# A change to a kernel

A Trainium2 kernel in raw Bass. Each change is traced through the code before it is run; then its result is given, and at the end why.

## The inputs

From the reference program:

~~~python
kernel_name = 'mk_decoder_preln_d2_seqx_r8_1fea44'
~~~

The reference program's inputs, by name, type and shape:

~~~text
x: float32 [4, 256, 256]
ctx_1024: float32 [4, 256, 128]
L0_attn_Wq: float32 [256, 256]
L0_attn_Wk: float32 [64, 256]
L0_attn_Wv: float32 [64, 256]
L0_attn_Wo: float32 [256, 256]
L0_xattn_in_proj_w: float32 [256, 128]
L0_xattn_conv_w: float32 [256, 1, 4]
L0_xattn_conv_b: float32 [256]
L0_xattn_x_proj_w: float32 [40, 256]
L0_xattn_dt_proj_w: float32 [256, 8]
L0_xattn_dt_proj_b: float32 [256]
L0_xattn_A_log: float32 [256, 16]
L0_xattn_D: float32 [256]
L0_ffn_gate_w: float32 [704, 256]
L0_ffn_up_w: float32 [704, 256]
L0_ffn_down_w: float32 [256, 704]
L0_ffn_gate_s: float32 [704]
L0_ffn_up_s: float32 [704]
L0_ffn_down_s: float32 [256]
L1_attn_w_qkv: float32 [3072, 256]
L1_attn_w_o: float32 [256, 2048]
L1_attn_qn_g: float32 [128]
L1_attn_qn_b: float32 [128]
L1_attn_kn_g: float32 [128]
L1_attn_kn_b: float32 [128]
L1_xattn_in_proj_w: float32 [256, 128]
L1_xattn_conv_w: float32 [256, 4]
L1_xattn_conv_b: float32 [256]
L1_xattn_x_proj_w: float32 [40, 256]
L1_xattn_dt_proj_w: float32 [256, 8]
L1_xattn_dt_proj_b: float32 [256]
L1_xattn_A_log: float32 [256, 16]
L1_xattn_D: float32 [256]
L1_ffn_Wr: float32 [32, 256]
L1_ffn_br: float32 [32]
L1_ffn_W1: float32 [32, 128, 256]
L1_ffn_W2: float32 [32, 256, 128]
L1_ffn_Ws1: float32 [256, 256]
L1_ffn_Ws2: float32 [256, 256]
~~~

## The kernel

This version passes the check below. Parts that the changes do not touch are left out, as marked.

~~~python
from contextlib import ExitStack
import concourse.bass as bass
import numpy as np
# ... lines 4 to 9 stand in the diff
AX = mybir.AxisListType
P = 128
B, S, HID = 4, 256, 256
T = B * S
NT = T // P
HC = HID // P
DM, DI, DS, DC, DR = 128, 256, 16, 4, 8
DT = DI // P
# ... lines 18 to 25 left out
NI = (INTER + P - 1) // P
# ... lines 27 to 29 left out
E, G, KG, K, M, SH = 32, 8, 4, 6, 128, 256
# ... lines 31 to 33 left out
WRING = 4
# ... lines 35 to 37 left out
PK_DB = PK_CB + DT
# ... lines 39 to 41 left out
C_ON_DVE = {0: [n for n in range(DS) if n % 3 != 1], 1: [n for n in range(DS) if n % 3 == 1]}
# ... lines 43 to 47 left out
class Chain:
# ... lines 49 to 54 left out
    def wait(self, mark=None):
        self.eng.wait_ge(self.sem, self.n if mark is None else mark)
    def link(self, ins):
        self.step(ins)
        self.wait()
def build(nc, io, out):
    ctx = ExitStack()
    with ctx:
        def sb(name, shape, dt=F32):
            return ctx.enter_context(nc.sbuf_tensor(name, shape, dt))
        def sem(name):
            return ctx.enter_context(nc.semaphore(name))
        X = sb("X", [P, NT, HID])
        H = sb("H", [P, NT, HID])
        hT = sb("hT", [P, HC, T])
        ctxp = sb("ctxp", [P, B, S + DC - 1])
        pkb = sb("pkb", [P, PK_N])
        pk = [pkb, pkb]
# ... lines 73 to 78 stand in the diff
        U = ACC
# ... lines 80 to 85 stand in the diff
        identb = sb("identb", [P, P], BF16)
        mask0 = sb("mask0", [P, W0 + P], BF16)
        mask1 = sb("mask1", [P, 3 * P], BF16)
        tabs = sb("tabs", [P, 6, 2, D1])
# ... lines 90 to 94 left out
        ones1 = sb("ones1", [1, P])
        WA = sb("WA", [P, H1 * HID])
        WGU = WA[:, 0:HC * 2 * INTER].rearrange("p (c n) -> p c n", c=HC)
        WO1 = WA[:, 0:H1 * HID].rearrange("p (h n) -> p h n", h=H1)
        fsc = sb("fsc", [P, 3, NI])
        dsc = sb("dsc", [P, HID])
        WB = sb("WB", [P, HC, NQ1 + 2 * NK1])
        WQKV0 = WB[:, 0, 0:HC * NQKV0].rearrange("p (c n) -> p c n", c=HC)
        WO0 = WB[:, 0, HC * NQKV0:HC * NQKV0 + HC * HID].rearrange("p (c n) -> p c n", c=HC)
# ... lines 104 to 110 stand in the diff
        def ar(k0, n):
            return arena[:, int(k0 * kb):int(k0 * kb) + n]
        Q0 = ar(0, NT * NQKV0).rearrange("p (t n) -> p t n", t=NT)
        RA = ar(12, NT * NQK0).rearrange("p (t n) -> p t n", t=NT)
        RB = ar(22, NT * NQK0).rearrange("p (t n) -> p t n", t=NT)
        SQ0 = ar(12, NT * NQKV0)
        K40 = ar(12, NT * KV0 * P).rearrange("p (t g n) -> p t g n", t=NT, g=KV0)
        cos0 = ar(32, 2 * NQK0).rearrange("p (h n) -> p h n", h=2)
        sin0 = ar(35, 2 * NQK0).rearrange("p (h n) -> p h n", h=2)
        qT0 = ar(32, KV0 * T).rearrange("p (g t) -> p g t", g=KV0)
        kT0 = ar(40, KV0 * T).rearrange("p (g t) -> p g t", g=KV0)
        TH0 = ar(12, REP0 * (W0 + P)).rearrange("p (r n) -> p r n", r=REP0)
        PT0 = [z.rearrange("p (r k q) -> p r k q", r=REP0, k=2) for z in (WB[:, 1, 0:REP0 * 2 * S], ar(22, REP0 * 2 * S))]
        st0 = ar(30, 4 * NT * NQKV0 // D0).rearrange("p (i n) -> p i n", i=4)
        ones32 = sb("ones32", [P, D0])
        rden0 = ar(17, S)
        aT0 = H[:].rearrange("p (g t) d -> p g (t d)", g=KV0)
        WDN = ar(40, NI * HID).rearrange("p (i n) -> p i n", i=NI)
        hid0 = ar(0, NI * T).rearrange("p (i t) -> p i t", i=NI)
# ... lines 130 to 135 left out
        JB = ar(8, 1024).rearrange("p (t n) -> p t n", t=2)
        R = ar(12, 1024).rearrange("p (t n) -> p t n", t=2)
        KT = [ar(16 + 4 * s, 1024).rearrange("p (h q) -> p h q", h=KV1) for s in range(2)]
        QT = [ar(24 + 4 * s, 1024).rearrange("p (h q) -> p h q", h=REP1) for s in range(2)]
        V1 = [ar(32 + 4 * s, 1024).rearrange("p (t n) -> p t n", t=2) for s in range(2)]
        P1 = [ar(40 + 1.5 * s, 384) for s in range(2)]
        PT1 = [ar(43 + 1.5 * s, 384) for s in range(2)]
        aT1 = [ar(46 + s, 256) for s in range(2)]
# ... lines 144 to 150 left out
        job_s = lambda j: (QT[1].rearrange("p h q -> p (h q)").rearrange("p (t n) -> p t n", t=2)) if j == 1 else SQ
        v_bank = lambda b: 0 if b else 3
        GB = [ar(4 * s, T) for s in range(WRING)]
        MR = [ar(16 + 4 * s, T) for s in range(2)]
# ... lines 155 to 160 stand in the diff
            at[0] += n
            z = arena[:, at[0] - n:at[0]]
            return z if len(shape) == 1 else z.rearrange("p (t n) -> p t n", t=shape[0])
        rS, rW, rGate = router(NT, E), router(NT, E), router(NT, E)
        rg = [router(NT * G) for i in range(6)]
        rGW, rGM = router(NT, G + 4), router(NT, G + 4)
        rMS, rME = router(NT, E + 2), router(NT, E + 2)
        rM8, rT8, rE8 = router(NT, 8), router(NT, 8), router(NT, 8)
        rsum = router(2, NT)
        ps = ctx.enter_context(nc.psum_tensor("ps", [P, 8, 512], F32))
        bc_dram = nc.dram_tensor("bc_dram", [2, DS, 2, T], F32, kind="Internal").ap()
        gate_dram = nc.dram_tensor("gate_dram", [E, T], F32, kind="Internal").ap()
        ld = {n: sem("ld_" + n) for n in ("ctx", "pk0", "pk1", "x", "ident", "masks", "rope0", "rope1", "wqkv0",
                                          "wo0", "ffn", "wdn", "wqkv1", "wo1", "shared", "route")}
        ld_bc = [sem(f"ld_bc{s}") for s in range(SB_LOADS)]
        ld_we = [sem(f"ld_we{s}") for s in range(WRING)]
        ld_gb = [sem(f"ld_gb{s}") for s in range(WRING)]
        names = """act_chain dve_chain pool_chain init lw_ready conv_mm conv_tanh u_ready xdbl_mm dt_low_copied bc_copied bc_stored
            dtpre_mm sp_abs sp_exp sp_ln delta_ready da_cols_zero da_ready dbu_ready scan_done c_dve c_pool ssm_acc
            ln_mv ln_rstd ln_h ln_tr_mm ln_tr_act ln_tr_dve qkv0_mm qkv0_copied rope0_rot rope0_sq rope0_done k4_ready tr0_mm tr0_copied
# ... lines 181 to 187 stand in the diff
        xr = io["x"].rearrange("b (h p) d -> p (b h) d", p=P)
        outr = out.rearrange("b (h p) d -> p (b h) d", p=P)
        XN_ATT0, XN_GATE0, XN_FFN, XN_ATT1, XN_GATE1 = 2, 4, 6, 10, 12
        XN = {0: 0, 1: XN_ATT0, 2: XN_GATE0, 3: XN_FFN, 4: XN_ATT1, 5: XN_GATE1}
# ... lines 192 to 195 left out
        def _(sp):
# ... lines 197 to 201 left out
            sp.dma_start(ident[:], io["ident"]).then_inc(ld["ident"], 16)
# ... lines 203 to 208 left out
            def load_bc(g):
# ... lines 210 to 214 left out
                src = bc_dram[g // DS, g % DS].rearrange("r t -> (r t)").partition_broadcast(P)
                sp.dma_start(BCb[g % SB_LOADS][:].rearrange("p r t -> p (r t)"), src).then_inc(ld_bc[g % SB_LOADS], 16)
# ... lines 217 to 222 left out
            sp.dma_start(WA[:, 0:HC * 2 * INTER], io["ffn"]).then_inc(ld["ffn"], 16)
# ... lines 224 to 231 left out
            sp.dma_start(WB[:], io["wqkv1"]).then_inc(ld["wqkv1"], 16)
# ... lines 233 to 236 left out
            for i in range(2):
                sp.dma_start(WS[i], io["we"][E + i]).then_inc(ld["shared"], 16)
            sp.dma_start(WRT, io["wrt"]).then_inc(ld["route"], 16)
            sp.dma_start(BR, io["br"]).then_inc(ld["route"], 16)
            for e in range(WRING):
                sp.dma_start(WE[e], io["we"][e]).then_inc(ld_we[e], 16)
            sp.wait_ge(s["gate_stored"], 16)
            for e in range(WRING):
# ... lines 245 to 251 stand in the diff
                sp.wait_ge(s["x_new"], XN_GATE1 + 1 + hf)
                sp.dma_start(outr[:, 4 * hf:4 * hf + 4, :], X[:, 4 * hf:4 * hf + 4, :]).then_inc(s["out_done"], 16)
            sp.wait_ge(s["out_done"], 32)
        @block.gpsimd
        def _(pool):
            gp = nc.gpsimd
            ch = Chain(pool, s["pool_chain"])
            gp.memset(mhalf[:], -0.5).then_inc(s["init"], 1)
            gp.memset(ones32[:], 1.0).then_inc(s["init"], 1)
            gp.memset(ones1[:], 1.0).then_inc(s["init"], 1)
            floor = float(np.exp(np.float32(-SOFTCAP)))
            gp.memset(PT0[0][:, :, 0, W0:S], floor).then_inc(s["pt0_fill"], 1)
            gp.memset(PT0[0][:, :, 1, 0:P], floor).then_inc(s["pt0_fill"], 1)
            pool.wait_ge(s["init"], 3)
            def ln_rstd(L):
                for hf in range(2):
                    z = slice(4 * hf, 4 * hf + 4)
                    pool.wait_ge(s["ln_mv"], NT * L + 4 * hf + 4)
                    ch.link(gp.tensor_scalar(lnve[:, z], lnmv[:, z, 1], 1e-5, None, ALU.add))
                    gp.tensor_tensor(lnrs[:, z], lnve[:, z], mhalf[:, z], ALU.pow).then_inc(s["ln_rstd"], 1)
            def zero_cols(l):
                pool.wait_ge(s["delta_ready"], l + 1)
                for slot in range(2):
                    gp.memset(dA[slot][:].rearrange("p d (b s) -> p (d b) s", b=B)[:, :, 0:1], 0.0).then_inc(s["da_cols_zero"], 1)
            def ssm_step(l, n):
# ... lines 277 to 281 left out
                else:
                    pool.wait_ge(s["scan_done"], g + 1)
                    pool.wait_ge(ld_bc[g % SB_LOADS], 16 * (g // SB_LOADS + 1))
                    gp.tensor_tensor(h[:], h[:], cb.unsqueeze(1).broadcast_to([P, DT, T]), ALU.mult).then_inc(s["c_pool"], 1)
# ... lines 286 to 290 left out
                if True:
                    gp.tensor_tensor(ACC[:], ACC[:], h[:], ALU.add).then_inc(s["ssm_acc"], 1)
# ... lines 293 to 295 left out
            gp.memset(PT0[1][:, :, 0, W0:S], floor).then_inc(s["pt0_fill"], 1)
            gp.memset(PT0[1][:, :, 1, 0:P], floor).then_inc(s["pt0_fill"], 1)
# ... lines 298 to 301 left out
            for i in range(NI):
                m = mlen(i)
                gp.tensor_tensor(WDN[0:m, i, :], WDN[0:m, i, :], dsc[0:m, :], ALU.mult).then_inc(s["wdn_ready"], 1)
# ... lines 305 to 307 left out
            for c in range(HC):
                w = WB[:, c, 0:NQ1 + NK1].rearrange("p (h d) -> p h d", d=D1)
                gp.tensor_tensor(w, w, wmean[:, c, :].unsqueeze(2).broadcast_to([P, H1 + KV1, D1]), ALU.add).then_inc(s["w1_centered"], 1)
# ... lines 311 to 316 left out
            def job(j):
                pool.wait_ge(s["job_sum"], j + 1)
                st = jst[:, j % 2]
                ch.link(gp.tensor_scalar(st[:, 1, :], st[:, 0, :], 1.0 / D1, 1e-5, ALU.mult, ALU.add))
                gp.tensor_tensor(st[:, 2, :], st[:, 1, :], mhalf[:], ALU.pow).then_inc(s["job_rstd"], 1)
                pool.wait_ge(s["job_rot"], 3 * (j + 1))
                gp.tensor_tensor(job_a(j), job_a(j), job_b(j), ALU.add).then_inc(s["job_add"], 1)
            left = DS - SSM1_IN_FFN
            for kind, a in ATT1_PLAN:
                if kind == "sum":
                    job(JOB[a])
                if kind == "scan":
# ... lines 329 to 334 stand in the diff
            ch = Chain(act, s["act_chain"])
            def conv_tanh(l, d):
                act.wait_ge(s["conv_mm"], DT * l + d + 1)
# ... lines 338 to 341 left out
                sc.activation(DEL[:, d, :], ps[:, c0:c0 + 2, :].rearrange("p a b -> p (a b)"), ACT.Tanh,
                              bias=cbh[:, d:d + 1], scale=0.5).then_inc(s["conv_tanh"], 1)
            def xdbl_copy(l):
                act.wait_ge(s["xdbl_mm"], 2 * l + 1)
                c0 = CONV_BANK[l]
                sc.copy(dA[0][0:DR, 0, :], ps[0:DR, c0:c0 + 2, :].rearrange("p a b -> p (a b)")).then_inc(s["dt_low_copied"], 1)
                act.wait_ge(s["xdbl_mm"], 2 * l + 2)
                sc.copy(dA[1][0:2 * DS, 0, :], ps[0:2 * DS, c0 + 2:c0 + 4, :].rearrange("p a b -> p (a b)")).then_inc(s["bc_copied"], 1)
                act.wait_ge(s["bc_copied"], l + 1)
                act.dma_start(bc_dram[l].rearrange("n r t -> (n r) t"), dA[1][0:2 * DS, 0, :]).then_inc(s["bc_stored"], 16)
            def softplus(l):
                for d in range(DT):
                    act.wait_ge(s["dtpre_mm"], DT * l + d + 1)
                    c0 = CONV_BANK[l] + 2 * d
                    sc.activation(hS[0][:, d, :], ps[:, c0:c0 + 2, :].rearrange("p a b -> p (a b)"), ACT.Abs,
                                  bias=pk[l][:, PK_DB + d:PK_DB + d + 1]).then_inc(s["sp_abs"], 1)
                act.wait_ge(s["sp_abs"], DT * (l + 1))
                sc.activation(hS[0][:], hS[0][:], ACT.Exp, scale=-1.0).then_inc(s["sp_exp"], 1)
            def softplus_ln(l):
                act.wait_ge(s["bc_stored"], 16 * (l + 1))
                act.wait_ge(s["sp_exp"], l + 1)
                sc.activation(dA[1][:], hS[0][:], ACT.Ln, bias=1.0).then_inc(s["sp_ln"], 1)
            def neg_a(l):
# ... lines 365 to 367 left out
                sc.activation(negA[:], pk[l][:, PK_A:PK_A + DT * DS], ACT.Exp).then_inc(s["nega_exp"], 1)
                act.wait_ge(s["nega_exp"], l + 1)
                sc.mul(negA[:], negA[:], -1.0).then_inc(s["nega_ready"], 1)
            def ssm_step(l, n):
# ... lines 372 to 378 left out
                for d in range(DT):
                    o = bands(dA[g % 2][:, d, :])[:, :, 1:S]
                    sc.activation(o, bands(DEL[:, d, :])[:, :, 1:S], ACT.Exp,
                                  scale=negA[:, d * DS + n:d * DS + n + 1]).then_inc(s["da_ready"], 1)
            def ln_tr_copy(i, halves=(0, 1)):
                for hf in halves:
                    act.wait_ge(s["ln_tr_mm"], 4 * i + 2 * hf + 1)
                    sc.copy(hT[:, 0, 512 * hf:512 * hf + 512], ps[:, TR_BANK[i][hf], :]).then_inc(s["ln_tr_act"], 1)
# ... lines 387 to 393 left out
            for t in range(NT):
                act.wait_ge(s["qkv0_mm"], t + 1)
                sc.copy(Q0[:, t, :], ps[:, 4 + t % 4, 0:NQKV0]).then_inc(s["qkv0_copied"], 1)
# ... lines 397 to 399 left out
            sc.activation(SQ0, Q0.rearrange("p t n -> p (t n)"), ACT.Square).then_inc(s["rope0_sq"], 1)
# ... lines 401 to 405 left out
            for i in range(8):
# ... lines 407 to 409 left out
                sc.copy(dst, ps[:, 4 + i % 4, :]).then_inc(s["tr0_copied"], 1)
            nstep = 2
            for u in range(B * KV0):
# ... lines 413 to 415 left out
                sc.activation(TH0, ps[:, 0:REP0, 0:W0 + P], ACT.Tanh, scale=SCORE0).then_inc(s["s0_tanh"], 1)
# ... lines 417 to 421 left out
                sc.activation(pt[:, :, 0, 0:W0], TH0[:, :, 0:W0], ACT.Exp, scale=SOFTCAP).then_inc(s["s0_exp"], 1)
                sc.activation(pt[:, :, 1, P:S], TH0[:, :, W0:W0 + P], ACT.Exp, scale=SOFTCAP).then_inc(s["s0_exp"], 1)
# ... lines 424 to 430 left out
            def gate_tanh(l):
                for hf in range(2):
                    act.wait_ge(s["ln_h"], NT * (3 * l + 1) + 4 * hf + 4)
                    sc.activation(hT[:, hf, :], H[:, 4 * hf:4 * hf + 4, :].rearrange("p a b -> p (a b)"), ACT.Tanh,
                                  scale=0.5).then_inc(s["gate_tanh"], 1)
# ... lines 436 to 441 left out
            for j in range(2 * NI):
# ... lines 443 to 447 left out
                sc.activation(fth[j % 2][0:m, :], ps[0:m, 2 * (j % 2), :], ACT.Tanh,
                              scale=fsc[0:m, 2, j // 2:j // 2 + 1]).then_inc(s["f_tanh"], 1)
# ... lines 450 to 461 left out
            def job_sq(j):
# ... lines 463 to 466 left out
                sc.activation(job_s(j), ps[:, k:k + 2, :], ACT.Square).then_inc(s["job_sq"], 1)
            def job_copy(b, i, x):
# ... lines 469 to 475 left out
                sc.copy(dst[:, 2 * x:2 * x + 2, :].rearrange("p a b -> p (a b)"), ps[:, 2, :]).then_inc(s["job_tr_copied"], 1)
            def v_copy(b):
# ... lines 478 to 481 left out
                sc.copy(V1[b % 2], ps[:, k:k + 2, :]).then_inc(s["v_copied"], 1)
# ... lines 483 to 491 left out
            def pt_copy(u):
# ... lines 493 to 495 left out
                sc.copy(PT1[u % 2], ps[:, 5, 0:3 * P]).then_inc(s["pt1_copied"], 1)
            def at_copy(u):
# ... lines 498 to 500 left out
                sc.copy(aT1[u % 2], ps[:, 6, 0:S]).then_inc(s["at1_copied"], 1)
            for kind, a in ATT1_PLAN:
# ... lines 503 to 516 left out
                    pt_copy(a)
                elif kind == "at":
                    at_copy(a)
                elif kind == "da":
# ... lines 521 to 543 stand in the diff
            ch = Chain(dve, s["dve_chain"])
            def lw(l):
                dve.wait_ge(ld[f"pk{l}"], 48 - 16 * l)
                if l:
# ... lines 548 to 552 left out
            def u_half(l):
                for d in range(DT):
                    dve.wait_ge(s["conv_tanh"], DT * l + d + 1)
                    c0 = CONV_BANK[l] + 2 * d
                    ch.step(v.tensor_scalar(DU[:, d, :], ps[:, c0:c0 + 2, :].rearrange("p a b -> p (a b)"),
                                            pk[l][:, PK_CB + d:PK_CB + d + 1], 0.5, ALU.add, ALU.mult))
                return ch.n
            def u_calc(l, mark):
                for d in range(DT):
                    ch.wait(mark - DT + 1 + d)
                    v.scalar_tensor_tensor(U[:, d, :], DEL[:, d, :], 1.0, DU[:, d, :], ALU.add, ALU.mult).then_inc(s["u_ready"], 1)
# ... lines 564 to 585 left out
            def ssm_dbu(l, n):
# ... lines 587 to 593 left out
                v.tensor_tensor(h[:], DU[:], bcb[:, 0:1, :].broadcast_to([P, DT, T]), ALU.mult).then_inc(s["dbu_ready"], 1)
            def ssm_scan(l, n):
# ... lines 596 to 600 left out
                v.tensor_tensor_scan(f(h), f(a), f(h), 0.0, ALU.mult, ALU.add).then_inc(s["scan_done"], 1)
                if n in C_ON_DVE[l]:
                    dve.wait_ge(s["scan_done"], g + 1)
                    v.tensor_tensor(h[:], h[:], bcb[:, 1:2, :].broadcast_to([P, DT, T]), ALU.mult).then_inc(s["c_dve"], 1)
# ... lines 605 to 626 left out
            def ln_tr_copy(i, hf):
                dve.wait_ge(s["ln_tr_mm"], 4 * i + 2 * hf + 2)
                v.tensor_copy(hT[:, 1, 512 * hf:512 * hf + 512], ps[:, TR_BANK[i][hf] + 1, :]).then_inc(s["ln_tr_dve"], 1)
            def residual(bank0, ready, count, hf):
                dve.wait_ge(s[ready], count)
                x = X[:, 4 * hf:4 * hf + 4, :].rearrange("p t d -> p (t d)")
                v.tensor_tensor(x, x, ps[:, bank0 + 2 * hf:bank0 + 2 * hf + 2, :].rearrange("p a b -> p (a b)"),
                                ALU.add).then_inc(s["x_new"], 1)
# ... lines 635 to 664 left out
            v.tensor_tensor(q3, q3, wide(st0[:, 0, :]), ALU.subtract).then_inc(s["rope0_rot"], 1)
# ... lines 666 to 780 left out
            def job_sum(b, i):
# ... lines 782 to 785 left out
                v.tensor_reduce(jst[:, j % 2, 0, :], job_s(j).rearrange("p t (h d) -> p (t h) d", d=D1), AX.X, ALU.add).then_inc(s["job_sum"], 1)
            def job_rope(b, i):
# ... lines 788 to 792 left out
                for t in range(2):
                    for h in range(REP1):
                        c = slice(D1 * h, D1 * h + D1)
                        v.scalar_tensor_tensor(R[:, t, c], job_a(j)[:, t, c], jst[:, j % 2, 2, REP1 * t + h:REP1 * t + h + 1],
                                               tabs[:, 3 * x + 2, t, :], ALU.mult, ALU.add).then_inc(s["job_rope"], 1)
# ... lines 798 to 810 left out
            for kind, a in ATT1_PLAN:
# ... lines 812 to 827 left out
                elif kind == "res":
                    dve.wait_ge(s["o1_mm"], H1 * (a + 1))
                    x = X[:, 2 * a:2 * a + 2, :].rearrange("p t d -> p (t d)")
                    v.tensor_tensor(x, x, ps[:, 7, :], ALU.add).then_inc(s["x_new"], 1)
            for hf in both:
                ln_stats(4, hf)
            gate(1)
            for hf in both:
# ... lines 836 to 849 stand in the diff
            ch.step(v.tensor_tensor(rg[0], col(0), col(1), ALU.max))
            ch.step(v.tensor_tensor(rg[1], col(0), col(1), ALU.min))
            ch.step(v.tensor_tensor(rg[2], col(2), col(3), ALU.max))
            ch.link(v.tensor_tensor(rg[3], col(2), col(3), ALU.min))
            ch.step(v.tensor_tensor(rg[4], rg[0], rg[2], ALU.max))
            ch.step(v.tensor_tensor(rg[5], rg[0], rg[2], ALU.min))
            ch.link(v.tensor_tensor(rg[1], rg[1], rg[3], ALU.max))
            ch.link(v.tensor_tensor(rg[1], rg[1], rg[5], ALU.max))
            ch.link(v.tensor_tensor(rGW[:, :, 0:G], rg[4].rearrange("p (t g) -> p t g", g=G),
                                    rg[1].rearrange("p (t g) -> p t g", g=G), ALU.add))
# ... lines 860 to 862 left out
            ch.link(v.tensor_copy(rT8[:, :, 0:KG], rM8[:, :, 0:KG]))
# ... lines 864 to 866 left out
            ch.link(v.tensor_scalar(rGM, rGM, -2.0, None, ALU.is_equal))
            ch.link(v.tensor_tensor(rW.rearrange("p t (g e) -> p t g e", e=EPG), rS.rearrange("p t (g e) -> p t g e", e=EPG),
                                    rGM[:, :, 0:G].unsqueeze(3).broadcast_to([P, NT, G, EPG]), ALU.mult))
            ch.link(v.tensor_copy(rMS[:, :, 0:E], rW))
            for t in range(NT):
                ch.step(v.max(rM8[:, t, :], rMS[:, t, 0:E]))
            ch.wait()
            ch.link(v.tensor_copy(rE8[:, :, 0:K], rM8[:, :, 0:K]))
# ... lines 875 to 877 left out
            ch.link(v.tensor_scalar(rME, rME, -2.0, None, ALU.is_equal))
            ch.link(v.tensor_tensor(rW, rS, rME[:, :, 0:E], ALU.mult))
            ch.link(v.tensor_reduce(rsum[:, 0, :], rW, AX.X, ALU.add))
            ch.link(v.tensor_scalar(rsum[:, 0, :], rsum[:, 0, :], 1e-20, None, ALU.add))
# ... lines 882 to 898 stand in the diff
        @block.tensor
        def _(pe):
            mm, tr = nc.tensor.matmul, nc.tensor.transpose
            def conv(l):
                pe.wait_ge(s["lw_ready"], l + 1)
                pe.wait_ge(ld["ctx"], 16)
                for d in range(DT):
                    for hf in range(2):
                        for k in range(DC):
                            last = mm(ps[:, CONV_BANK[l] + 2 * d + hf, :], LW[l][:, k, P * d:P * d + P], ctxp[:, 2 * hf:2 * hf + 2, k:k + S],
# ... lines 909 to 935 left out
            def ln_ready(i, hf):
                pe.wait_ge(s["ln_tr_act"], 2 * i + hf + 1)
                pe.wait_ge(s["ln_tr_dve"], 2 * i + hf + 1)
            conv(0)
            pe.wait_ge(ld["ident"], 16)
# ... lines 941 to 952 left out
            for i in range(8):
                g, part, hf = i // 4, (i // 2) % 2, i % 2
                pe.wait_ge(s["tr0_copied"], i - 3) if i >= 4 else pe.wait_ge(s["qkv0_copied"], NT)
                for t in range(4):
                    tile = Q0[:, 4 * hf + t, :]
                    if part == 0:
                        src = tile[:, P * g:P * g + P]
                    else:
                        pe.wait_ge(s["k4_ready"], g + 1)
                        src = K40[:, 4 * hf + t, g, :]
# ... lines 963 to 966 left out
            def s0(u):
# ... lines 968 to 972 left out
                for r in range(REP0):
# ... lines 974 to 976 left out
                    last = mm(ps[:, r, W0:W0 + P], kT0[rows, g, q0 + P:q0 + S], qT0[rows, g, q0 + P:q0 + S], start=False, stop=True,
                              skip_group_check=True)
                last.then_inc(s["s0_mm"], 1)
            def pv0(u):
                b, g = u // KV0, u % KV0
                pe.wait_ge(s["s0_exp"], 2 * (u + 1))
                pe.wait_ge(s["init"], 3)
# ... lines 984 to 1043 left out
            pe.wait_ge(s["w1_centered"], HC)
# ... lines 1045 to 1080 left out
            def s1(u):
# ... lines 1082 to 1091 left out
                mm(ps[:, 3 + p, P:3 * P], q[:, h % REP1, P:S], k[:, g, :], start=False, stop=True, skip_group_check=True).then_inc(s["s1_mm"], 1)
# ... lines 1093 to 1099 left out
            def pv1(u):
# ... lines 1101 to 1108 left out
                mm(ps[:, 6, P:S], va[:, 1, D1 * g:D1 * g + D1], PT1[u % 2][:, S:3 * P], start=False, stop=True,
                   skip_group_check=True).then_inc(s["pv1_mm"], 1)
# ... lines 1111 to 1121 left out
            for kind, a in ATT1_PLAN:
# ... lines 1123 to 1128 left out
                elif kind == "tr":
# ... lines 1130 to 1134 left out
                elif kind == "pv":
                    pv1(a)
                elif kind == "o":
                    o1(a)
# ... lines 1139 to 1196 stand in the diff
def att1_plan():
    units = B * H1
    parts = {}
    def at(slot, *p):
        parts.setdefault(slot, []).append(p)
    def rope_job(slot, b, i):
        at(slot, "proj", (b, i))
        at(slot, "sq", (b, i))
        at(slot + 1, "rot", (b, i))
        at(slot + 1, "sum", (b, i))
        at(slot + 3, "rope", (b, i))
        for x in range(2):
            at(slot + 4, "tr", (b, i, x))
            at(slot + 4, "trc", (b, i, x))
    def v_job(slot, b):
        at(slot, "v", b)
        at(slot, "vc", b)
# ... lines 1214 to 1227 left out
    ssm = []
    for n in range(SSM1_IN_FFN, DS):
        ssm += [("da", n), ("dbu", n), ("scan", n)]
    price = lambda p: cost.get(p[0], 0) * (2 if p[0] == "scan" and p[1] in C_ON_DVE[1] else 1)
    total = sum(price(p) for u in range(units) for p in parts.get(u, [])) + sum(price(p) for p in ssm)
    plan = []
    spent = 0.0
    ok = lambda q: 0 <= q < units
    for u in range(min(parts), units + 4):
        mine = parts.get(u, [])
        pick = lambda *kinds: [p for kind in kinds for p in mine if p[0] == kind]
        tr, trc = pick("tr"), pick("trc")
# ... lines 1240 to 1243 left out
        plan += tr[:1] + trc[:1]
# ... lines 1245 to 1248 left out
        if ok(u - 2):
            plan += [("pv", u - 2), ("at", u - 2)]
        if ok(u - 3):
            plan.append(("o", u - 3))
        plan += tr[1:] + trc[1:]
        plan += pick("ln1", "v", "vc", "proj")
        if ok(u - 1):
            plan += [("pt", u - 1), ("ptc", u - 1)]
# ... lines 1257 to 1263 stand in the diff
ATT1_PLAN = att1_plan()
JOB = {a: j for j, a in enumerate(a for kind, a in ATT1_PLAN if kind == "proj")}
V_AFTER = [sum(kind == "proj" for kind, a in ATT1_PLAN[:ATT1_PLAN.index(("v", b))]) for b in range(B)]
_ORDER = ["x", "ctxp", "pk0", "pk1", "dtw0", "dtw1", "ident", "identb", "mask0", "mask1", "cos0", "sin0", "rope1", "gains",
          "wqkv0", "wo0", "ffn", "wdn", "skip", "fsc", "dsc", "wqkv1", "wo1", "we", "wrt", "br"]
def _layout(i):
# ... lines 1270 to 1276 left out
    chan = lambda z: z.reshape(DT, P, -1).transpose(1, 0, 2).reshape(P, -1)
    rows = lambda z: np.broadcast_to(z.reshape(1, -1), (P, z.size))
    for l in range(2):
        q = lambda n: a[f"L{l}_xattn_{n}"]
        cw = q("conv_w").reshape(DI, DC)
        xp = q("x_proj_w")
        order = list(range(DR)) + [DR + DS * r + n for n in range(DS) for r in range(2)]
        o[f"pk{l}"] = np.concatenate([q("in_proj_w").T, rows(cw.T), chan(q("conv_b")), chan(q("dt_proj_b")),
                                      chan(q("A_log")), chan(xp[order].T)], 1)
        o[f"dtw{l}"] = q("dt_proj_w").T
    wt = lambda w: w.T.reshape(-1, P, w.shape[0]).transpose(1, 0, 2)
    o["wqkv0"] = wt(np.concatenate([a["L0_attn_Wq"], a["L0_attn_Wk"], a["L0_attn_Wv"]], 0))
    o["wo0"] = wt(a["L0_attn_Wo"])
    gu = wt(np.concatenate([a["L0_ffn_gate_w"], a["L0_ffn_up_w"]], 0)).reshape(P, -1)
    dn = np.zeros((NI * P, HID), f)
    dn[:INTER] = a["L0_ffn_down_w"].T
    o["ffn"], o["wdn"] = gu, dn.reshape(NI, P, HID).transpose(1, 0, 2)
    o["skip"] = np.stack([chan(a[f"L{l}_xattn_D"]) for l in range(2)], 1)
    sc = np.zeros((2, NI * P), f)
    sc[0, :INTER], sc[1, :INTER] = a["L0_ffn_gate_s"], a["L0_ffn_up_s"]
    o["fsc"] = sc.reshape(2, NI, P).transpose(2, 0, 1)
    o["dsc"] = rows(a["L0_ffn_down_s"])
    o["wqkv1"] = wt(a["L1_attn_w_qkv"])
    o["wo1"] = wt(a["L1_attn_w_o"])
    w1 = np.concatenate([a["L1_ffn_W1"], a["L1_ffn_Ws1"].reshape(2, M, HID)], 0)
    w2 = np.concatenate([a["L1_ffn_W2"], a["L1_ffn_Ws2"].reshape(HID, 2, M).transpose(1, 0, 2)], 0)
# ... lines 1303 to 1309 stand in the diff
    o["ident"] = np.eye(P, dtype=f)
    o["identb"] = np.eye(P).astype(bf16)
    k, qn = np.arange(P)[:, None], np.arange(W0)[None, :]
    m0 = np.where((k <= qn) & (k > qn - WIN0), 0.0, -100.0)
# ... lines 1314 to 1321 left out
    half = lambda z: z.reshape(2, P, -1).transpose(1, 0, 2)
# ... lines 1323 to 1338 left out
~~~

## The check

Each version is built for the chip and then run in the instruction-level simulator with its race detector on. The run must end, and the outputs must be finite and agree with the reference within bounds. A version can fail by a data race, a semaphore race, a deadlock, NaN or inf, wrong values, a read of memory that it has not written, or a refusal by the build. The simulator fills memory that was never written with NaN and refuses most reads of bytes that still belong to an earlier tile.

## Change 1, to the kernel above

~~~diff
--- before.py
+++ after.py
@@ -4,6 +4,7 @@
 from concourse import mybir
 F32 = mybir.dt.float32
 BF16 = mybir.dt.bfloat16
+F32R = mybir.dt.float32r
 I32 = mybir.dt.int32
 ALU = mybir.AluOpType
 ACT = mybir.ActivationFunctionType
@@ -73,6 +74,7 @@
         skip = sb("skip", [P, 2, DT])
         dtw = [sb(f"dtw{l}", [DR, DI]) for l in range(2)]
         LW = [pk[l][:, PK_CW:PK_CW + DC * DI].rearrange("p (k n) -> p k n", k=DC) for l in range(2)]
+        scan_base = nc.sbuf_base
         DEL = sb("DEL", [P, DT, T])
         DU = sb("DU", [P, DT, T])
         ACC = sb("ACC", [P, DT, T])
@@ -80,6 +82,11 @@
         dA = [sb(f"dA{s}", [P, DT, T]) for s in range(2)]
         hS = [sb(f"hS{s}", [P, DT, T]) for s in range(2)]
         BCb = [sb(f"BCb{s}", [P, 2, T]) for s in range(SB_LOADS)]
+        def split(name, place, shape):
+            return nc.alloc_sbuf_tensor_at(name, shape, F32R, offset=scan_base + place * DT * T * 4)
+        hTh, hTl = split("hTh", 0, [P, HC, T]), split("hTl", 1, [P, HC, T])
+        MHh, MHl = split("MHh", 2, [P, 2, T]), split("MHl", 3, [P, 2, T])
+        Wh, Wl = split("Wh", 4, [P, WRING, 512]), split("Wl", 5, [P, WRING, 512])
         negA = sb("negA", [P, DT * DS])
         cbh = sb("cbh", [P, DT])
         ident = sb("ident", [P, P])
@@ -104,7 +111,7 @@
         WE = [WB[:, 0, 512 * s:512 * s + 512] for s in range(WRING)]
         WS = [WB[:, 1, 512 * s:512 * s + 512] for s in range(2)]
         WRT = WB[:, 1, 1024:1024 + HC * E].rearrange("p (c e) -> p c e", c=HC)
-        BR = WB[0:1, 1, 1024 + HC * E:1024 + HC * E + E]
+        BR = WB[0:E, 1, 1024 + HC * E:1024 + HC * E + 1]
         wmean = sb("wmean", [P, HC, H1 + KV1])
         arena = sb("arena", [P, 48 * 256])
         kb = 256
@@ -155,6 +162,7 @@
         MG = [ar(24 + 4 * s, T) for s in range(2)]
         MH = [ar(32 + 4 * s, T) for s in range(2)]
         gT = ar(40, T)[0:E, :]
+        rET = ar(44, T)[0:E, :]
         at = [24 * kb]
         def router(*shape):
             n = int(np.prod(shape))
@@ -181,7 +189,8 @@
             s0_mm s0_tanh s0_exp pv0_mm at0_ready o0_mm x_new fsc_ready gate_tanh gate_y gate_mm nega_exp nega_ready pt0_fill
             f_mm f_tanh f_hid fd_mm wdn_ready w1_mean w1_centered tabs_ready job_mm job_sq job_rot job_sum job_rstd job_add job_rope
             job_tr_mm job_tr_copied v_mm v_copied s1_mm s1_max s1_exp s1_norm pt1_mm pt1_copied pv1_mm at1_copied o1_mm
-            r_mm r_exp r_gate gt_mm gt_copied gate_stored m_mm m_relu m_gated m_hid m_out out_done""".split()
+            r_bias r_mm r_exp r_tr r_sum r_gate gt_mm gt_copied gate_stored h_hi h_lo_dve h_lo_pool w_hi w_lo
+            m_mm m_relu m_sq m_gated m_hid m_hi m_lo m_out out_done""".split()
         s = {n: sem(n) for n in names}
         block = ctx.enter_context(nc.Block())
         bands = lambda a: a.rearrange("p (b s) -> p b s", b=B)
@@ -245,7 +254,8 @@
                 sp.dma_start(GB[e], gate_dram[e].partition_broadcast(P)).then_inc(ld_gb[e], 16)
             with sp.Fori(1, E // WRING, 1) as i:
                 for k in range(WRING):
-                    sp.wait_ge(s["m_out"], WRING * i + (k - WRING + 3))
+                    sp.wait_ge(s["w_lo"], WRING * i + (k - WRING + 3))
+                    sp.wait_ge(s["m_gated"], WRING * i + (k - WRING + 1))
                     sp.dma_start(WE[k], io["we"][bass.ds(WRING * i + k, 1)].rearrange("a p n -> (a p) n")).then_inc(ld_we[k], 16)
                     sp.dma_start(GB[k], gate_dram[bass.ds(WRING * i + k, 1)].rearrange("a t -> (a t)").partition_broadcast(P)).then_inc(ld_gb[k], 16)
             for hf in range(2):
@@ -329,6 +339,35 @@
                     ssm_step(1, a)
             ln_rstd(4)
             ln_rstd(5)
+            def w_low(x, src):
+                slot = x % WRING
+                gp.tensor_tensor(Wl[:, slot, :], src, Wh[:, slot, :].bitcast(F32), ALU.subtract).then_inc(s["w_lo"], 1)
+            def hid_low(p):
+                gp.tensor_tensor(MHl[:, p, :], MH[p], MHh[:, p, :].bitcast(F32), ALU.subtract).then_inc(s["m_lo"], 1)
+            for x in range(2):
+                pool.wait_ge(s["w_hi"], x + 1)
+                w_low(x, WS[x])
+            pool.wait_ge(s["h_hi"], 2)
+            z = slice(512, 1024)
+            gp.tensor_tensor(hTl[:, :, z], hT[:, :, z], hTh[:, :, z].bitcast(F32), ALU.subtract).then_inc(s["h_lo_pool"], 1)
+            for x in range(2, 4):
+                pool.wait_ge(s["w_hi"], x + 1)
+                w_low(x, WE[x - 2])
+            for x in range(2):
+                pool.wait_ge(s["m_hi"], x + 1)
+                hid_low(x)
+            with pool.Fori(0, E // WRING - 1, 1) as i:
+                for k in range(WRING):
+                    pool.wait_ge(s["w_hi"], WRING * i + (k + 5))
+                    w_low(k, WE[(k + 2) % WRING])
+                    pool.wait_ge(s["m_hi"], WRING * i + (k + 3))
+                    hid_low(k % 2)
+            for e in range(E - WRING, E):
+                if e + 2 < E:
+                    pool.wait_ge(s["w_hi"], e + 5)
+                    w_low(e, WE[(e + 2) % WRING])
+                pool.wait_ge(s["m_hi"], e + 3)
+                hid_low(e % 2)
         @block.scalar
         def _(act):
             sc = nc.scalar
@@ -521,23 +560,57 @@
                     ssm_step(1, a)
             gate_tanh(1)
             ln_tr_copy(3)
+            for hf in range(2):
+                act.wait_ge(s["ln_tr_dve"], 6 + hf + 1)
+                act.wait_ge(s["ln_tr_act"], 6 + hf + 1)
+                z = slice(512 * hf, 512 * hf + 512)
+                sc.copy(hTh[:, :, z], hT[:, :, z]).then_inc(s["h_hi"], 1)
+            def w_high(x, src):
+                sc.copy(Wh[:, x % WRING, :], src).then_inc(s["w_hi"], 1)
+            def relu(p):
+                sc.activation(MR[p], ps[:, 2 * p:2 * p + 2, :].rearrange("p a b -> p (a b)"), ACT.Relu).then_inc(s["m_relu"], 1)
+            def hid_high(p):
+                sc.copy(MHh[:, p, :], MH[p]).then_inc(s["m_hi"], 1)
+            act.wait_ge(ld["shared"], 32)
+            for x in range(2):
+                w_high(x, WS[x])
+            act.wait_ge(ld["route"], 32)
+            sc.mul(BR, BR, -1.0).then_inc(s["r_bias"], 1)
             act.wait_ge(s["r_mm"], 1)
-            sc.activation(rS.rearrange("p t e -> p (t e)"), ps[:, 0, 0:NT * E], ACT.Exp, scale=-1.0).then_inc(s["r_exp"], 1)
-            def relu(x, p):
-                sc.activation(MR[p], ps[:, 2 * p:2 * p + 2, :].rearrange("p a b -> p (a b)"), ACT.Relu).then_inc(s["m_relu"], 1)
-            act.wait_ge(s["m_mm"], 1)
-            relu(0, 1)
-            act.wait_ge(s["m_mm"], 2)
-            relu(1, 0)
+            act.wait_ge(s["r_bias"], 1)
+            sc.activation(rET, ps[0:E, 4:6, :].rearrange("p a b -> p (a b)"), ACT.Exp, scale=-1.0, bias=BR).then_inc(s["r_exp"], 1)
+            for x in range(2, 4):
+                act.wait_ge(ld_we[x - 2], 16)
+                w_high(x, WE[x - 2])
+            for x in range(2):
+                act.wait_ge(s["m_mm"], x + 1)
+                relu(x)
+                act.wait_ge(s["m_relu"], x + 1)
+                sc.activation(MH[x], MR[x], ACT.Square).then_inc(s["m_sq"], 1)
+                act.wait_ge(s["m_sq"], x + 1)
+                hid_high(x)
             act.wait_ge(s["gt_mm"], 1)
             sc.copy(gT, ps[0:E, 2:4, :].rearrange("p a b -> p (a b)")).then_inc(s["gt_copied"], 1)
             act.wait_ge(s["gt_copied"], 1)
             act.dma_start(gate_dram, gT).then_inc(s["gate_stored"], 16)
-            with act.Fori(0, E // WRING, 1) as i:
+            def expert(e, k, load_count, ahead=True, first=False):
+                act.wait_ge(s["m_mm"], e + 3)
+                if not first:
+                    act.wait_ge(s["m_hid"], e - 1)
+                relu(k % 2)
+                act.wait_ge(s["m_out"], e + 1)
+                if ahead:
+                    act.wait_ge(ld_we[(k + 2) % WRING], load_count)
+                    w_high(k, WE[(k + 2) % WRING])
+                act.wait_ge(s["m_hid"], e + 1)
+                hid_high(k % 2)
+            for e in range(WRING):
+                expert(e, e, 16 * ((e + 2) // WRING + 1), first=(e < 2))
+            with act.Fori(1, E // WRING - 1, 1) as i:
                 for k in range(WRING):
-                    act.wait_ge(s["m_mm"], WRING * i + (k + 3))
-                    act.wait_ge(s["m_hid"], WRING * i + (k + 1))
-                    relu(0, (k + 1) % 2)
+                    expert(WRING * i + k, k, 16 * i + (16 if k < 2 else 32))
+            for e in range(E - WRING, E):
+                expert(e, e % WRING, 16 * ((e + 2) // WRING + 1), ahead=(e + 2 < E))
         @block.vector
         def _(dve):
             v = nc.vector
@@ -836,14 +909,14 @@
                 ln_apply(5, hf)
             for hf in both:
                 ln_tr_copy(3, hf)
-            def shared_hidden(x, p):
-                dve.wait_ge(s["m_relu"], x + 1)
-                f = ps[:, 2 * p:2 * p + 2, :].rearrange("p a b -> p (a b)")
-                v.scalar_tensor_tensor(MH[p], f, 0.0, MR[p], ALU.max, ALU.mult).then_inc(s["m_hid"], 1)
-            dve.wait_ge(s["r_exp"], 1)
+            z = slice(0, 512)
+            dve.wait_ge(s["h_hi"], 1)
+            v.tensor_tensor(hTl[:, :, z], hT[:, :, z], hTh[:, :, z].bitcast(F32), ALU.subtract).then_inc(s["h_lo_dve"], 1)
             for z in (rGW, rMS, rT8, rE8):
                 ch.step(v.memset(z, -1.0))
-            ch.link(v.tensor_scalar(rS, rS, 1.0, None, ALU.add))
+            dve.wait_ge(s["r_tr"], 1)
+            v.tensor_scalar(rS, ps[:, 6, 0:NT * E].rearrange("p (t e) -> p t e", t=NT), 1.0, None, ALU.add).then_inc(s["r_sum"], 1)
+            dve.wait_ge(s["r_sum"], 1)
             ch.link(v.reciprocal(rS, rS))
             q4 = rS.rearrange("p t (g e) -> p (t g) e", e=EPG)
             col = lambda i: q4[:, :, i]
@@ -882,17 +955,15 @@
             ch.link(v.reciprocal(rsum[:, 1, :], rsum[:, 0, :]))
             ch.link(v.tensor_tensor(rW, rW, rsum[:, 1, :].unsqueeze(2).broadcast_to([P, NT, E]), ALU.mult))
             v.tensor_scalar(rGate, rW, ROUTE_SCALE, None, ALU.mult).then_inc(s["r_gate"], 1)
-            shared_hidden(0, 1)
-            shared_hidden(1, 0)
             with dve.Fori(0, E // WRING, 1) as i:
                 for k in range(WRING):
-                    p = (k + 1) % 2
+                    p = k % 2
                     f = ps[:, 2 * p:2 * p + 2, :].rearrange("p a b -> p (a b)")
                     dve.wait_ge(ld_gb[k], 16 * i + 16)
                     dve.wait_ge(s["m_relu"], WRING * i + (k + 3))
                     v.scalar_tensor_tensor(MG[p], f, 0.0, GB[k], ALU.max, ALU.mult).then_inc(s["m_gated"], 1)
                     dve.wait_ge(s["m_gated"], WRING * i + (k + 1))
-                    dve.wait_ge(s["m_out"], WRING * i + (k + 1))
+                    dve.wait_ge(s["m_lo"], WRING * i + (k + 1))
                     v.tensor_tensor(MH[p], MG[p], MR[p], ALU.mult).then_inc(s["m_hid"], 1)
             for hf in both:
                 residual(4, "m_out", E + 2, hf)
@@ -1139,58 +1210,68 @@
             gate_tr(1)
             ln_tr(3)
             pe.wait_ge(ld["route"], 32)
-            pe.wait_ge(s["init"], 3)
-            ln_ready(3, 1)
+            for hf in range(2):
+                ln_ready(3, hf)
+                for c in range(HC):
+                    last = mm(ps[0:E, 4 + hf, :], WRT[:, c, :], hT[:, c, 512 * hf:512 * hf + 512], start=(c == 0), stop=(c == HC - 1))
+            last.then_inc(s["r_mm"], 1)
+            def in_parts(out, wh, wl, xh, xl, start, stop, **kw):
+                mm(out, wh, xh, start=start, stop=False, **kw)
+                mm(out, wh, xl, start=False, stop=False, **kw)
+                return mm(out, wl, xh, start=False, stop=stop, **kw)
+            def w1(p, slot):
+                for hf in range(2):
+                    z = slice(512 * hf, 512 * hf + 512)
+                    for c in range(HC):
+                        m = slice(M * c, M * c + M)
+                        last = in_parts(ps[:, 2 * p + hf, :], Wh[:, slot, m], Wl[:, slot, m], hTh[:, c, z], hTl[:, c, z],
+                                        start=(c == 0), stop=(c == HC - 1))
+                last.then_inc(s["m_mm"], 1)
+            def w2(p, slot, first=False, final=False):
+                w = slice(HC * M, HC * M + HID)
+                for t in range(NT):
+                    z = slice(P * t, P * t + P)
+                    last = in_parts(ps[:, 4 + t // 2, 256 * (t % 2):256 * (t % 2) + 256], MHh[:, p, z], MHl[:, p, z],
+                                    Wh[:, slot, w], Wl[:, slot, w], start=(first and t % 2 == 0), stop=final, skip_group_check=True)
+                last.then_inc(s["m_out"], 1)
+            pe.wait_ge(s["h_lo_dve"], 1)
+            pe.wait_ge(s["h_lo_pool"], 1)
+            pe.wait_ge(s["w_lo"], 1)
+            w1(0, 0)
+            pe.wait_ge(s["r_exp"], 1)
             for t in range(NT):
-                o = ps[:, 0, E * t:E * t + E]
-                mm(o, ones1[:], BR, start=True, stop=False)
-                for c in range(HC):
-                    last = mm(o, hT[:, c, P * t:P * t + P], WRT[:, c, :], start=False, stop=(c == HC - 1))
-            last.then_inc(s["r_mm"], 1)
-            def w1(p, w):
-                for hf in range(2):
-                    for c in range(HC):
-                        last = mm(ps[:, 2 * p + hf, :], w[:, M * c:M * c + M], hT[:, c, 512 * hf:512 * hf + 512],
-                                  start=(c == 0), stop=(c == HC - 1))
-                last.then_inc(s["m_mm"], 1)
-            def w2(p, w, first=False, final=False):
-                for t in range(NT):
-                    last = mm(ps[:, 4 + t // 2, 256 * (t % 2):256 * (t % 2) + 256], MH[p][:, P * t:P * t + P], w[:, HC * M:HC * M + HID],
-                              start=(first and t % 2 == 0), stop=final, skip_group_check=True)
-                last.then_inc(s["m_out"], 1)
-            pe.wait_ge(ld["shared"], 32)
-            w1(1, WS[0])
-            pe.wait_ge(s["r_exp"], 1)
-            w1(0, WS[1])
+                last = tr(ps[:, 6, E * t:E * t + E], rET[:, P * t:P * t + P], ident[0:E, 0:E])
+            last.then_inc(s["r_tr"], 1)
+            pe.wait_ge(s["w_lo"], 2)
+            w1(1, 1)
+            pe.wait_ge(s["m_lo"], 1)
+            pe.wait_ge(s["r_sum"], 1)
+            w2(0, 0, first=True)
+            pe.wait_ge(s["w_lo"], 3)
+            w1(0, 2)
+            pe.wait_ge(s["m_lo"], 2)
+            w2(1, 1)
             pe.wait_ge(s["r_gate"], 1)
-            pe.wait_ge(s["m_hid"], 1)
             for t in range(NT):
                 last = tr(ps[0:E, 2 + t // 4, P * (t % 4):P * (t % 4) + P], rGate[:, t, :], ident[:])
             last.then_inc(s["gt_mm"], 1)
-            w2(1, WS[0], first=True)
             pe.wait_ge(s["gt_copied"], 1)
-            pe.wait_ge(ld_we[0], 16)
-            w1(1, WE[0])
-            pe.wait_ge(s["m_hid"], 2)
-            w2(0, WS[1])
+            pe.wait_ge(s["w_lo"], 4)
+            w1(1, 3)
             with pe.Fori(0, E // WRING - 1, 1) as i:
                 for k in range(WRING):
-                    p = (k + 1) % 2
-                    kn = (k + 1) % WRING
-                    pe.wait_ge(ld_we[kn], 16 * i + (16 if kn else 32))
-                    pe.wait_ge(s["m_hid"], WRING * i + (k + 2))
-                    w1(1 - p, WE[kn])
-                    pe.wait_ge(s["m_hid"], WRING * i + (k + 3))
-                    w2(p, WE[k])
-            for k in range(WRING):
-                e = E - WRING + k
-                p = (k + 1) % 2
-                if k + 1 < WRING:
-                    pe.wait_ge(ld_we[k + 1], 16 * (E // WRING))
-                    pe.wait_ge(s["m_hid"], e + 2)
-                    w1(1 - p, WE[k + 1])
-                pe.wait_ge(s["m_hid"], e + 3)
-                w2(p, WE[k], final=(k == WRING - 1))
+                    pe.wait_ge(s["w_lo"], WRING * i + (k + 5))
+                    pe.wait_ge(s["m_gated"], WRING * i + (k + 1))
+                    w1(k % 2, k)
+                    pe.wait_ge(s["m_lo"], WRING * i + (k + 3))
+                    w2(k % 2, (k + 2) % WRING)
+            for e in range(E - WRING, E):
+                if e + 2 < E:
+                    pe.wait_ge(s["w_lo"], e + 5)
+                    pe.wait_ge(s["m_gated"], e + 1)
+                    w1(e % 2, e % WRING)
+                pe.wait_ge(s["m_lo"], e + 3)
+                w2(e % 2, (e + 2) % WRING, final=(e == E - 1))
 SSM1_IN_FFN = 3
 FFN_SSM_AT = [10]
 PREP_XDBL, PREP_DT = 1, 3
@@ -1257,7 +1338,7 @@
         plan += pick("sq", "wo1", "rope", "rot", "sum")
         if ok(u):
             spent += sum(price(p) for p in mine)
-            while ssm and spent + price(ssm[0]) / 2 < total * (u + 1) / units:
+            while ssm and spent + price(ssm[0]) / 2 < total * (u + 1) / (0.9 * units):
                 spent += price(ssm[0])
                 plan.append(ssm.pop(0))
     return plan + ssm
@@ -1303,7 +1384,7 @@
     w1 = w1.transpose(0, 2, 1).reshape(E + 2, HC, P, M).transpose(0, 2, 1, 3).reshape(E + 2, P, HC * M)
     o["we"] = np.concatenate([w1, w2.transpose(0, 2, 1)], 2)
     o["wrt"] = wt(a["L1_ffn_Wr"])
-    o["br"] = a["L1_ffn_br"].reshape(1, E)
+    o["br"] = a["L1_ffn_br"].reshape(E, 1)
     g = [a["L1_attn_" + n] for n in ("qn_g", "qn_b", "kn_g", "kn_b")]
     sw = lambda z: np.concatenate([z[D1 // 2:], z[:D1 // 2]])
     o["gains"] = np.stack([rows(z) for z in (g[0], g[1], sw(g[0]), sw(g[1]), g[2], g[3], sw(g[2]), sw(g[3]))], 1)
~~~

### Trace

1. Hunks in order.
- F32R dtype name added.
- `scan_base = nc.sbuf_base` taken before DEL.
- Six F32R tensors hTh, hTl, MHh, MHl, Wh, Wl placed at scan_base + 0..5 times DT*T*4.
- BR becomes a [E,1] column.
- rET added at arena 44 kb; MG, MH, gT and `at = [24 * kb]` stay.
- Semaphores r_bias, r_tr, r_sum, h_*, w_*, m_sq, m_hi, m_lo added.
- SP ring waits move to w_lo and m_gated.
- Pool gains the low parts.
- ACT gains the high parts, the Square of the shared experts and a new exp.
- DVE loses shared_hidden and reads rS from bank 6.
- PE gets a transposed router matmul, three-part w1/w2 and a new order.
- The att1_plan pace becomes 0.9; br is laid out as (E,1).

2. Placement of the aliases. DT*T*4 = 2*1024*4 = 8192 bytes. Tensors after scan_base are DEL, DU, ACC, dA0, dA1, hS0, so places 0..5 match them one to one. Wh is 4*512*4 = 8192 bytes, which fits. The first write is ACT's `sc.copy(hTh...)` after `ln_tr_dve` 7, which follows DVE's gate(1), its ln_apply(5) and the whole layer-1 scan in DVE's order. Pool's own w_low waits `w_hi`, whose ACT copy stands behind that `ln_tr_dve` wait, so Pool's scan steps are complete by then. These bytes are free.

3. Operand kinds. Each split is written by an engine copy or subtract with an F32R output, and read by Pool or DVE through `.bitcast(F32)`. All matmul operands in in_parts are F32R on both sides. Pool touches only SBUF: hT, WB, MH and the splits. No illegal operand is visible.

4. Router logits. `mm(ps[0:E, 4 + hf, :], WRT..., hT...)`: K=128, M=32, N=512, one bank each. BR is scaled by -1 after `ld["route"]` 32, and exp(-x - b) waits `r_bias` 1 and `r_mm` 1. PE transposes rET [32,128] with ident [32,32] into bank 6, 8*32 = 256 columns, after `r_exp` 1. DVE adds 1 after `r_tr` 1. w2(0,0,first=True) waits `r_sum` 1, so banks 4 to 6 are released before it clears them. For odd t, start is False on cleared bits, so the first product overwrites and the next two add. TR_BANK stands in unprinted lines; the ln_ready(3, hf) waits cover its copies.

5. Weight ring. Sequence x uses slot x%4. PE w1 order is x=0,1,2,3, then i=0,k=0 waits w_lo 5 and uses slot 0. ACT writes Wh slot 0 for x=4 after `m_out` e+1 with e=0, so w2 of x=0 is done. Pool writes Wl slot 0 after w_hi 5, which carries the same order. At i=6,k=3, e=27: w_lo 32, w1 on slot 3; m_lo 30, w2 on slot 1. The tail e=28, 29 waits w_lo 33, 34, and 34 are produced: 4+28+2. Counts agree.

6. SP reload. For i=1,k=0 it waits w_lo 4+(0-4+3)=3, meaning WE[0] (x=2) has been split, and m_gated 1, meaning GB[0] has been read. ACT's loop at e=4,k=0 waits ld_we[2] at 16*1+16 = 32, the second load of slot 2, which is x=8 (expert 6). Right.

7. Hidden ring in the loop. DVE writes MH[p] for e after `m_lo` e+1: the low part of x=e is finished, and it also follows that x's hid_high. ACT writes MHh[p] for e after m_out e+1, when w2 of x=e has ended. For e=0: MHh[0] held x=0, m_out 1. Closed.

8. MR ring. ACT relu for e≥2 waits m_hid e-1, the product of expert e-2. For e=0 and 1, MR is read only by ACT's own Square, which hid_high's wait on m_sq covers. The PSUM pair for the next w1 is freed by m_gated e+1, and DVE's gated step also waits on m_relu e+3. Closed.

9. The removed shared_hidden. It ran on DVE after `rGate`, so MH[0] was first written after every router operation in DVE's order. Now ACT writes it: `sc.activation(MH[x], MR[x], ACT.Square)`. Does MH[0] share bytes with router tiles? `at` starts at 24*256 = 6144 floats. NT*E = 256. Sizes: rS, rW, rGate 768; six rg of 64 make 384 (1152); rGW, rGM 2*96 (1344); rMS, rME 2*272 (1888); rM8, rT8, rE8 3*64 (2080); rsum 16 (2096). Hence rE8 is 8160..8224 and rsum 8224..8240. MH[0] = ar(32, T) is 8192..9216. The last 32 floats of rE8 and all 16 of rsum lie inside MH[0].

10. Is there an order between ACT's Square for x=0 and DVE's uses? ACT waits `m_mm` 1 and `m_relu` 1. m_mm 1 comes from w1(0,0), which waits h_lo_dve, h_lo_pool and w_lo 1 only. On DVE, after h_lo_dve, come `v.memset(rE8, -1.0)`, then r_tr, then `rE8[:, :, 0:K]`, then `v.tensor_reduce(rsum[:, 0, :]...)`, the reciprocal and the final rsum multiply. ACT waits for none of r_sum, r_gate or dve_chain before the Square; its first wait behind r_gate is gt_mm, after both shared experts. In the other direction, DVE's printed router waits (r_tr, r_sum) say nothing about the Square: r_tr can come before it. Unprinted lines between are chain operations as far as can be seen, and no wait by DVE could put ACT's write after rsum's last use without making DVE rewrite the bytes after ACT.

11. Consequence. DVE writes rE8 partitions 0..127, floats 8192..8224, and rsum, while ACT writes and reads MH[0] and Pool reads it in hid_low(0). These are unordered write/write and write/read pairs. The short Square is likely to land in the middle of the long DVE chain, so either the gates or the shared expert's first 48 tokens would be spoiled as well. Other overlaps: MG lies over the router tiles, but DVE's write to it waits `ld_gb`, whose loads stand behind `gate_stored`, `gt_copied`, `gt_mm` and `r_gate`; rET at 44 kb and gT at 40 kb lie beyond MH[1]'s end at 40 kb.

12. Remaining: the 0.9 pace only moves scans earlier in a plan that all engines share, and the leftovers are appended. gT's banks 2 and 3 are written after `m_lo` 2, hence after relu(1). No deadlock shows in the PE order: w1(0), transposes, w1(1), w2(0), each with an earlier producer.

13. Weighing: waits and counts elsewhere hold. The arena overlap of MH[0] with rE8 and rsum is unordered on every schedule once the Square moved to ACT, and the race detector should meet it before the outputs are compared. The forecast is a data race.

Verdict before the run: it fails with a data race (chance of passing: 5 in 100).

### Result

The version failed with a data race.

~~~text
RaceCondition: Single-core race (core 0)
WRITE(arena) without proper synchronization with prior op WRITE(arena) which is DVE instruction #932, but this WRITE is only synchronized with DVE instructions through #928.
Prior Instruction I-3711 : DVE Memset out=[dt.float32@arena_set+8160:[[12288, 128], [1, 64]]] mode=Const constant=3212836864  update:S[dve_chain]++1
Current Instruction I-1860 : ACT Activation wait:S[m_relu]>=1 out=[dt.float32@arena_set+8192:[[12288, 128], [1, 1024]]] in=[dt.float32@arena_set+4096:[[12288, 128], [1, 1024]], 0, 1, 0] func=ActivationFunctionType.Square  update:S[m_sq]++1
~~~

## Trying a fix

Steps 9 to 11 found this fault. The prior write is the DVE memset of `rE8`, floats 8160 to 8224; the current one is ACT's Square into `MH[0]` from 8192, ordered only through DVE #928, before memset #932. The router tiles must end by 8192; folding one tile into dead ones adds no wait.

~~~diff
--- before.py
+++ after.py
@@ -173,5 +173,5 @@
         rg = [router(NT * G) for i in range(6)]
         rGW, rGM = router(NT, G + 4), router(NT, G + 4)
-        rMS, rME = router(NT, E + 2), router(NT, E + 2)
+        rMS, rME = router(NT, E + 2), ar(27, NT * (E + 2)).rearrange("p (t n) -> p t n", t=NT)
         rM8, rT8, rE8 = router(NT, 8), router(NT, 8), router(NT, 8)
         rsum = router(2, NT)
~~~

`rME` takes 272 floats from 6912, inside the 384 of `rg`, whose last printed read is linked into `rGW` before `rME` is likely written. The router tiles then end at 7968, so `rE8` and `rsum` clear `MH[0]`. The new risk is a use of `rg` or an early use of `rME` in left-out lines. A second race elsewhere in the new expert pipeline could also have been hidden, though its printed waits and counts agree. Chance of passing: 80 in 100.

The patched version passed the check.

The run confirms that moving `rME` to float 6912 removes the race with no added wait; the patched version was not run on a chip. It cures the fault and gives up no overlap and no part of the change. "must end by 8192" is too strict: tiles placed wholly elsewhere, or a semaphore path, could also do. That `rg` is dead when `rME` is written rests partly on left-out lines.

## Why change 1 failed

The rule comes from the architecture page of the Trainium skill: the engines run independently and synchronise only through semaphores, so accesses to the same bytes by two engines, at least one of them a write, need a semaphore path. In the passing kernel DVE wrote `rE8`, `rsum` and `MH[0]`: `shared_hidden` stood after the rGate operation in its queue, behind the `ch.link` waits that follow the last uses of `rE8` and `rsum`. The same page calls unsynchronised access a real hazard. On a chip, selection values, sums or hidden values could be spoiled; not run.

The trace in hindsight. Steps 9 and 10 decided it, and their offsets recount correctly. The ring counts recount too: `w_lo` 34, `m_lo` 30, `ld_we` 32. Step 3 is worded too widely: only the high splits `hTh`, `MHh` and `Wh` are read through `.bitcast(F32)`, while the low splits are read by PE alone; nothing in the verdict rests on it. Step 11's "likely to land in the middle" of the chain is a guess at timing; the message needs only the missing order. Step 4's use of TR_BANK and step 10's "as far as can be seen" rest on left-out lines. The trace named no second fault, and the patched version passed with the ring scheme and its waits unchanged.

To carry over. When a write or a read of a buffer moves to another engine, add up the offsets of everything overlaid on its bytes in the arena, and look for a semaphore path that replaces the old order.
